# A change to a kernel

A Trainium2 kernel in raw Bass. Each change is traced through the code before it is run; then its result is given, and at the end why.

## The inputs

From the reference program:

~~~python
kernel_name = 'mk_xattn_ffn_d1_seqx_r2_a8d380'
~~~

The reference program's inputs, by name, type and shape:

~~~text
x: float32 [2, 1024, 2048]
ctx_4096: float32 [2, 2048, 2048]
L0_xattn_x1_scale: float32 [1]
L0_xattn_x1_zp: float32 [1]
L0_xattn_x2_scale: float32 [1]
L0_xattn_x2_zp: float32 [1]
L0_ffn_gate: float32 [8, 16]
L0_ffn_kernel: float32 [2048, 2048]
L0_ffn_bias: float32 [2048]
L0_ffn_lora_A: float32 [16, 32, 2048]
L0_ffn_lora_B: float32 [16, 2048, 32]
L0_ffn_lora_A_shared: float32 [32, 2048]
L0_ffn_lora_B_shared: float32 [2048, 32]
~~~

## The kernel

This version passes the check below. Parts that the changes do not touch are left out, as marked.

~~~python
from contextlib import ExitStack
import concourse.bass as bass
from concourse import mybir
F32 = mybir.dt.float32
F16 = mybir.dt.float16
BF16 = mybir.dt.bfloat16
I32 = mybir.dt.int32
I16 = mybir.dt.int16
ALU = mybir.AluOpType
ACT = mybir.ActivationFunctionType
AX = mybir.AxisListType
RED = bass.bass_isa.ReduceOp
P = 128
ROUND = 1.5 * 2.0 ** 23
CENTRE = 127.0
ONES = 2.0 ** 5
COL_SCALE = 2.0 ** -16
EPS = 1e-5
Y_SCALE = 2.0 ** 9
A_TOP = 2.0 ** 3
P_SCALE = 2.0 ** -9
# ... lines 22 to 24 left out
def build(nc, x, ctx_in, par, w, bias, lora_a, lora_b, lora_as, lora_bs, out):
    NBATCH, TOK, D = x.shape
    KT = D // P
    TILES = TOK // P
    NW = 512
    NBLK = D // NW
    NG = 4
    GU = KT // NG
    NGATE = par.shape[1] - 4
    RANK = lora_bs.shape[0]
    NQ = lora_a.shape[2]
    GPB = NGATE // NBATCH
    GT = TOK // GPB
    TPG = GT // P
    RQ = RANK // NQ
    GQ = RQ * NGATE
# ... lines 41 to 51 left out
    with ExitStack() as es:
        def sb(name, shape, dt):
            return es.enter_context(nc.sbuf_tensor(name, shape, dt))
        def sem(name):
            return es.enter_context(nc.semaphore(name))
        x2 = sb("x2", [P, TILES, D], F32)
# ... lines 58 to 60 left out
        xn = sb("xn", [P, D], F32)
# ... lines 62 to 64 left out
        bias_sb = sb("bias_sb", [P, NW], F32)
# ... lines 66 to 69 left out
        psum = es.enter_context(nc.psum_tensor("psum", [P, 8, NW], F32))
        lhs_q = lhs[:, 0, :, :].bitcast(BF16)
        ring_q = ring[:, :, :, :, :].bitcast(BF16)
        hl_q = hl[:, :, :].bitcast(BF16)
        ring_i = ring[:, :, :, :, :].bitcast(I16)
# ... lines 75 to 80 left out
        col_parts = bias_sb[:, :].bitcast(F16).rearrange("p (h n) -> p h n", h=2)
        qfold = xn[:, D // 2 + NW:D].bitcast(F16).rearrange("p (h n) -> p h n", h=2)
        low = lhs[:, 1, :, :].rearrange("p k t -> p (k t)").bitcast(F32)
        hl32 = hl[:, :, :].rearrange("p h d -> p (h d)").bitcast(F32)
        KC = KT // NBLK
        def slot(c):
            return low[:, c * D:(c + 1) * D]
        def la_slot(c):
# ... lines 89 to 97 stand in the diff
        a_part = halves[4:6] + halves[0:2]
        b_part = a_part
        a_gates = slot(2).rearrange("p (g k r) -> p g k r", g=GPB, k=KT)
        a_f16 = slot(3).bitcast(F16).rearrange("p (n k m) -> p n k m", n=2, k=KT)
# ... lines 102 to 107 stand in the diff
            return slot(g % 2)
        ident = bias_sb[:, 0:P]
        S1, Z1, S2, Z2 = [pats_sb[:, i:i + 1] for i in range(4)]
# ... lines 111 to 116 left out
        (SP0, SP1, SP2, SP3, IS1, IS2, S12, SPARE, D2S, KD, T0, T1, MX_A, MX_W, MX_B, PW_A, PW_W, PW_B,
# ... lines 118 to 120 left out
        RSUM = sc[:, RSUM0:RSUM0 + TILES]
# ... lines 122 to 127 left out
        MV2 = sc[:, 80:84].rearrange("p (i m) -> p i m", i=2)
        VEPS2, ROOT2, RSTD2, T2 = [sc[:, 84 + 2 * i:86 + 2 * i] for i in range(4)]
        SCALE1, SHIFT1 = 92, 96
        AMX = sc[:, 112:112 + 4]
        NEG_HALF = sc[:, 104:106]
        def pair_cols(first, p):
            return sc[:, first + 2 * (p % 2):first + 2 * (p % 2) + 2]
        def tile_col(first, t):
            return sc[:, first + t % 4:first + t % 4 + 1]
        SUMS = TILES - 3
# ... lines 138 to 146 left out
        var_ready = sem("var_ready")
        rooted = sem("rooted")
# ... lines 149 to 154 stand in the diff
        dve_rows = sem("dve_rows")
        head_in = [sem("head_in0"), sem("head_in1")]
        head_act = sem("head_act")
# ... lines 158 to 162 left out
        q_turned = [sem(f"q_turned{n}") for n in range(TILES)]
# ... lines 164 to 167 left out
        chain = sem("chain")
        par_in = sem("par_in")
        consts = sem("consts")
        pats = sem("pats")
        gmat_in = sem("gmat_in")
        w_peaks = sem("w_peaks")
        la_in = [sem(f"la_in{n}") for n in range(NBLK)]
# ... lines 175 to 179 left out
        a_peaks = sem("a_peaks")
        sh_again = sem("sh_again")
        ag_dram = [sem(f"ag_dram{n}") for n in range(NBLK)]
# ... lines 183 to 188 left out
        red_in = sem("red_in")
        red_out = sem("red_out")
# ... lines 191 to 197 stand in the diff
        folded = sem("folded")
        summed = sem("summed")
# ... lines 200 to 261 left out
        @block.sync
        def _(sp):
# ... lines 264 to 270 stand in the diff
                sp.wait_ge(y_lo, b * TILES + t + 1)
                if t == 0:
# ... lines 273 to 275 left out
            def load_ctx(b, j, gs):
                for g in gs:
                    i = grp1(b, j, g)
                    if j or g >= 2:
                        sp.wait_ge(act_conv, act1(b, j, g) - 1)
                    if b == 0 and j == 1 and g < 2:
                        sp.wait_ge(act_conv, g + 1)
                    elif b:
                        sp.wait_ge(converted, i - 1)
                    sp.dma_start(stage[:, i % 2, :, :], ctx_v[b, j, g]).then_inc(stage_in[i % 2], 16)
# ... lines 286 to 288 left out
            def load_gates(b):
                if b == 0:
                    for n in range(NBLK):
                        sp.wait_ge(ag_dram[n], 16)
                    sp.wait_ge(be_full, 6)
# ... lines 294 to 297 left out
            def load_first_w(g):
                if g < 2:
                    sp.wait_ge(be_full, 2 + 2 * g)
                else:
                    sp.wait_ge(w_peaks, g - 1)
# ... lines 303 to 314 stand in the diff
            load_lora_b(0)
            load_ctx(0, 1, [2])
            load_lora_b(1)
            load_ctx(0, 1, [3])
            load_lora_b(2)
            load_lora_b(3)
            load_ctx(0, 2, [0, 1])
            load_gates(0)
            load_ctx(0, 2, [2, 3])
            load_first_w(0)
            load_first_w(1)
            load_ctx(0, 3, [0, 1])
# ... lines 327 to 330 left out
            def turn_next(b, t):
# ... lines 332 to 336 left out
                sp.dma_start_transpose(lhs_q[:, :, t * P:(t + 1) * P], q_scratch[t]).then_inc(turned[t % 2], 16)
            def ctx_block(b, j):
                for g in range(NG):
                    sp.wait_ge(act_conv, j * NG + (act1(b, 0, g) - 1))
                    h = grp1(b, 0, g) % 2
                    sp.dma_start(stage[:, h, :, :], ctx_v[b][bass.ds(j, 1), g].rearrange("a p u n -> p (a u) n")).then_inc(
                        stage_in[h], 16)
# ... lines 344 to 424 left out
        def _(pool):
            def load_x(tiles):
                for t in tiles:
# ... lines 428 to 457 stand in the diff
                               a_part[c].rearrange("p (g k r) -> p g k r", g=NGATE, k=KC)).then_inc(ag_dram[c], 16)
            def load_next_x(b, t):
                pool.wait_ge(q_rows, t + SUMS * b)
# ... lines 461 to 465 left out
            def load_residual(b, j):
                pool.wait_ge(stored, 16 * (blk2(b, 0) - (0 if j == NBLK - 1 else 1)) * TILES)
                pool.dma_start(x2[:, :, j * NW:(j + 1) * NW],
                               x_tok[b][:, :, j * NW:(j + 1) * NW]).then_inc(res_in[j], 16)
# ... lines 470 to 473 left out
            def add_bias(b, j, bb, reg):
# ... lines 475 to 479 left out
                pool.dma_start(bias_sb[:, :], bias_row[:, bass.ds(j * NW, NW)].to_broadcast([P, NW])).then_inc(bias_in, 16)
                pool.wait_ge(bias_in, (bb + 1) * 16)
                for t in range(TILES):
                    if not reg:
                        pool.wait_ge(normed2, b * TILES + t + 1)
                    v = x2[:, t, bass.ds(j * NW, NW)]
                    pool.tensor_tensor(v, v, bias_sb[:, :], ALU.add).then_inc(biased, 1)
            def store(b, j, bk, tiles=range(TILES)):
                for t in tiles:
                    pool.wait_ge(evicted, bk * TILES + t + 1)
                    pool.sem_inc(go, 1)
                    pool.dma_start(out_v[b][:, t, bass.ds(j, 1), :].rearrange("p a n -> p (a n)"),
                                   x2[:, t, bass.ds(j * NW, NW)]).then_inc(stored, 16)
            bias_row = bias.rearrange("(a n) -> a n", a=1)
            for b in range(NBATCH):
                if b == 0:
# ... lines 496 to 502 stand in the diff
                    largest(2, MX_B, PW_B)
                    store_a(b)
# ... lines 505 to 535 left out
                for t in range(TILES):
                    pool.wait_ge(evicted, blk(b, 1, NBLK - 1) * TILES + t + 1)
                    pool.dma_start(out_v[b][:, t, NBLK - 1, :], x2[:, t, (NBLK - 1) * NW:D]).then_inc(stored, 16)
            pool.wait_ge(stored, 16 * NBATCH * NBLK * TILES)
        @block.scalar
        def _(act):
            def root(b, ph, t):
# ... lines 543 to 564 stand in the diff
                act.activation(hl_q[:, h, :], xn[:, :], ACT.Identity, bias=ROUND_BACK,
                               accum_out=sc[:, bass.ds(t + RSUM0, 1)]).then_inc(q_rows, 1)
                act.wait_ge(q_rows, t + SUMS * b + 1)
                act.sem_inc(go_act, 1)
                act.dma_start(q_scratch[bass.ds(t, 1), :, :].rearrange("a p d -> p (a d)"),
                              hl_q[:, h, :]).then_inc(turned[h], 16)
# ... lines 571 to 577 stand in the diff
                    act.wait_ge(bg_dram[2], 16)
                act.activation(hl[:, 0, :], xn[:, :], ACT.Copy).then_inc(y_hi, 1)
            def conv_ctx(b, j, g, n_in):
                i = grp1(b, j, g)
# ... lines 582 to 589 stand in the diff
                act.activation(ring_i[:, g, 0, :, :].rearrange("p (h u) n -> p h (u n)", h=2), head_buf(g), ACT.Relu,
                               bias=Z2, scale=IS2).then_inc(head_act, 1)
            def conv_w(j, g, i, n_in, freed):
# ... lines 593 to 596 left out
                act.activation(ring[:, g, 0, :, :], stage[:, i % 2, :, :], ACT.Copy, scale=of_block(CW0, j)).then_inc(act_conv, 1)
            def conv_b(j, h, i, n_in, freed):
# ... lines 599 to 602 left out
                act.activation(b_st[:, 2 * h:2 * h + 2, :], stage[:, i % 2, 0:2, :], ACT.Copy, scale=of_block(CB0, j)).then_inc(act_conv, 1)
# ... lines 604 to 626 left out
            def ctx_block(b, j, gs=range(NG)):
                for g in gs:
                    conv_ctx(b, j, g, in_ctx(b, j, g))
# ... lines 630 to 640 left out
            def product_p(b, g):
# ... lines 642 to 644 left out
                act.activation(p_st[:, g, 0, :], psum[:, bank, GT:2 * GT], ACT.Copy,
                               scale=P_SCALE).then_inc(p_hi, 1)
            def a_eff_out(k):
                c = k // KC
                act.wait_ge(pa_full, k + 1)
# ... lines 650 to 657 stand in the diff
                               ACT.Copy).then_inc(pa_act, 1)
            def shared_hi(b):
                if b:
                    act.wait_ge(sh_again, 16)
                else:
                    act.wait_ge(a_scale, 1)
                    act.wait_ge(sh_in, 16)
                    act.wait_ge(be_full, 8)
                act.wait_ge(ag_in, 16 * (b + 1))
                for n in range(2):
                    last = act.activation(a_f16[:, n, :, RANK:R2], ash(b), ACT.Copy, scale=SA)
                last.then_inc(a_hi, 1)
            def gate_hi(b, g):
# ... lines 671 to 693 stand in the diff
                    act.wait_ge(csum_full, n + 1)
                    if b and j < 2:
                        act.wait_ge(biased, b * NBLK * TILES)
                    act.activation(col_parts[:, n % 2, :], psum[:, CB, :], ACT.Copy, scale=D1).then_inc(col_hi, 1)
                def row_term(t, first, last):
                    v = x2[:, t, first * NW:last * NW]
                    act.activation(v, v, ACT.Identity, bias=RC[:, t:t + 1]).then_inc(with_row, 1)
                def row_terms(first, last):
                    for t in range(TILES):
                        row_term(t, first, last)
# ... lines 704 to 715 stand in the diff
                        row_term(t, 0, 1)
                    for c in range(NBLK):
# ... lines 718 to 726 stand in the diff
                    column(0)
                    ctx_block(b, 1, [1])
                    act.wait_ge(res_in[0], 16)
                    row_terms(0, 1)
                    ctx_block(b, 1, [2, 3])
# ... lines 732 to 738 stand in the diff
                        act.wait_ge(res_in[j], 16)
                        row_terms(j, j + 1)
# ... lines 741 to 744 left out
                    if j < NBLK - 1:
                        ctx_block(b, j + 1, [2, 3])
# ... lines 747 to 785 left out
        def _(pe):
# ... lines 787 to 789 left out
            def group1(j, t, g):
                for u in range(GU):
                    k = g * GU + u
                    last = pe.matmul(psum[:, t, :], lhs_q[:, k, t * P:(t + 1) * P], ring_q[:, g, j % 2, u, :],
                                     start=(k == 0), stop=False)
                if g < NG - 1 and t == TILES - 1:
                    last.then_inc(ring_free, 1)
            def ring_ready(b, j, g):
                if b == 0 and j == 0 and g >= 2:
                    pe.wait_ge(head_conv, g - 1)
                else:
                    pe.wait_ge(converted, grp1(b, j, g) + 1)
            def column_sum(b, j):
                n = b * NBLK + j
                if n:
# ... lines 805 to 814 stand in the diff
                                             start=(g == 0 and u == 0), stop=(g == NG - 1 and u == GU - 1))
                    last.then_inc(csum_full, 1)
            def column_term(b, j, tiles):
                n = b * NBLK + j
                pe.wait_ge(col_ready, n + 1)
                for t in tiles:
                    pe.matmul(psum[:, t, :], ones[:, :], col_parts[:, n % 2, :], start=False, stop=True).then_inc(psum_full, 1)
            def tile_start(b, j, t):
                if j == 0:
# ... lines 824 to 833 stand in the diff
                for kk in range(KC):
                    bank = (c * KC + kk) % TILES
                    if c < 2:
                        pe.wait_ge(evicted, bank + 1)
                    else:
                        pe.wait_ge(pa_act, (c - 2) * KC + kk + 1)
                    for q in range(NQ):
                        last = pe.matmul(psum[:, bank, q * GQ:(q + 1) * GQ], la_slot(c)[:, q, kk * P:(kk + 1) * P], gmat,
                                         start=True, stop=True)
                    last.then_inc(pa_full, 1)
            def b_effective(n):
# ... lines 845 to 847 left out
                pe.wait_ge(pa_act, 2 * KC + n + 1)
                for h in range(2):
# ... lines 850 to 869 stand in the diff
                    b_effective(n)
            def first_by_tile(b, j):
                tail = 2 if j == NBLK - 1 else 0
                for t in range(TILES - tail):
                    tile_start(b, j, t)
                    for g in range(NG):
                        if t == 0:
                            ring_ready(b, j, g)
                        group1(j, t, g)
# ... lines 879 to 902 left out
            def base_group(t, g):
                for u in range(GU):
                    kk = g * GU + u
# ... lines 906 to 909 left out
                    last = pe.matmul(psum[:, t, :], lo, ring[:, g, 0, u, :], start=False, stop=False)
                if g == NG - 1:
                    last.then_inc(base_done, 1)
                elif t == TILES - 1:
                    last.then_inc(ring_free, 1)
# ... lines 915 to 919 left out
            def lora_in(b, g):
# ... lines 921 to 924 left out
                for kk in range(KT):
                    for h in range(2):
                        last = pe.matmul(psum[:, bank, 0:GT], a_st[:, kk, :], lhs[:, h, kk, g * GT:(g + 1) * GT],
# ... lines 928 to 986 left out
        def _(dve):
            steps = [0]
            def then(ins, lap=None):
                steps[0] += 1
                ins.then_inc(chain, 1)
                dve.wait_ge(chain, steps[0] if lap is None else lap + steps[0])
            dve.wait_ge(par_in, 16)
            then(dve.memset(ROUND_BACK, -(ROUND + CENTRE)))
            then(dve.memset(ONE, 1.0))
            then(dve.reciprocal(IS1, S1))
            then(dve.reciprocal(IS2, S2))
            then(dve.tensor_tensor(S12, S1, S2, ALU.mult))
            then(dve.tensor_scalar(T0, Z1, -1.0, CENTRE, ALU.mult, ALU.add))
            then(dve.tensor_scalar(T1, Z2, -1.0, CENTRE, ALU.mult, ALU.add))
            then(dve.tensor_scalar(D1, T0, COL_SCALE, None, ALU.mult))
            then(dve.tensor_tensor(D2S, T1, S12, ALU.mult))
# ... lines 1003 to 1009 stand in the diff
                                  gate_p.unsqueeze(1).to_broadcast([P, RQ, NGATE]), ALU.mult).then_inc(gmat_in, 1)
            def statistics(tiles, lap=None, first=0):
                for c, part in list(enumerate(tiles))[first:]:
                    last = dve.bn_stats(stats[:, 0, c, :], part)
                then(last, lap)
# ... lines 1015 to 1017 left out
                dve.tensor_scalar(VEPS, MV[:, 1:2], EPS, None, ALU.add).then_inc(var_ready, 1)
            def inverse_root(m, factor, lap=None):
                dve.wait_ge(rooted, m + 1)
                then(dve.reciprocal(RSTD, ROOT), lap)
                then(dve.tensor_scalar(T0, RSTD, RSTD, VEPS, ALU.mult, ALU.mult), lap)
                then(dve.tensor_scalar(T0, T0, -0.5, 1.5, ALU.mult, ALU.add), lap)
                then(dve.tensor_scalar(RSTD, RSTD, T0, factor, ALU.mult, ALU.mult), lap)
            def norm_next(b, t, lap=None):
                dve.wait_ge(x_in[0], t * 16 + 16 * (1 + 1))
                statistics([xn[:, c * NW:(c + 1) * NW] for c in range(NBLK)], lap)
                inverse_root(t + norm_no(b, 0, 0), 1.0, lap)
# ... lines 1029 to 1060 stand in the diff
                dve.tensor_scalar(RC, RSUM, D2S, KD, ALU.mult, ALU.add).then_inc(rows_ready, 1)
            def column_low(b, j):
                n = b * NBLK + j
                v = col_parts[P // 2:P, n % 2, :]
                dve.wait_ge(col_hi, n + 1)
                dve.scalar_tensor_tensor(out=v, in0=psum[P // 2:P, CB, :], scalar=D1[P // 2:P, :], in1=v,
                                         op0=ALU.mult, op1=ALU.subtract).then_inc(col_ready, 1)
            def ctx_group(b, j, g):
                dve.wait_ge(act_conv, act1(b, j, g) + 1)
                dve.tensor_scalar(ring_q[:, g, j % 2, :, :], ring_i[:, g, j % 2, :, :], 255.0, -CENTRE,
                                  ALU.min, ALU.add).then_inc(converted, 1)
                if b or j:
                    add_group(b, j, g)
            def head_group(g):
                dve.wait_ge(head_act, g - 1)
                dve.tensor_scalar(ring_q[:, g, 0, :, :], ring_i[:, g, 0, :, :], 255.0, -CENTRE,
                                  ALU.min, ALU.add).then_inc(head_conv, 1)
            def add_group(b, j, g):
                n = b * NBLK + j
                m = n - 1
# ... lines 1081 to 1088 stand in the diff
                                      ALU.add).then_inc(grouped, 1)
                if g == NG - 1:
                    dve.wait_ge(grouped, (m + 1) * (NG - 1))
                    dve.tensor_tensor(qsum[:, 0:2 * NW], qsum[:, 0:2 * NW], qsum[:, 2 * NW:4 * NW],
                                      ALU.add).then_inc(folded, 1)
                    dve.wait_ge(folded, m + 1)
                    dve.tensor_tensor(qfold[:, n % 2, :], qsum[:, 0:NW], qsum[:, NW:2 * NW], ALU.add).then_inc(summed, 1)
            def w_group(b, j, g):
# ... lines 1097 to 1099 left out
                dve.scalar_tensor_tensor(out=ring[:, g, 1, :, :], in0=stage[:, half_w(b, g), :, :], scalar=of_block(CW0, j),
                                         in1=ring[:, g, 0, :, :], op0=ALU.mult, op1=ALU.subtract).then_inc(converted, 1)
            def b_pair(b, j, h):
                dve.wait_ge(act_conv, act_b(b, j, h) + 1)
                v = b_st[R2:P, 2 * h:2 * h + 2, :]
                dve.scalar_tensor_tensor(out=v, in0=stage[R2:P, half_b(b, j, h), 0:2, :], scalar=of_block(CB0, j)[R2:P, :],
                                         in1=v, op0=ALU.mult, op1=ALU.subtract).then_inc(converted, 1)
            def evict1(b, j, t):
# ... lines 1108 to 1110 left out
                dve.scalar_tensor_tensor(out=v, in0=psum[:, t, :], scalar=S12, in1=v,
                                         op0=ALU.mult, op1=ALU.add).then_inc(evicted, 1)
# ... lines 1113 to 1116 left out
            def late_stats2(b, t, first=NBLK - 1):
                dve.wait_ge(evicted, blk(b, 0, NBLK - 1) * TILES + t + 1)
                for c in range(first, NBLK):
                    last = dve.bn_stats(stats[:, t % 2, c, :], x2[:, t, c * NW:(c + 1) * NW])
                then(last)
                then(dve.bn_aggr(MV, stats[:, t % 2, :, :]))
                dve.tensor_scalar(VEPS, MV[:, 1:2], EPS, None, ALU.add).then_inc(var_ready, 1)
            def stats2(b, t):
                late_stats2(b, t, 0)
            def norm2(b, t):
                inverse_root(norm_no(b, 1, t), Y_SCALE)
                dve.tensor_scalar(xn[:, :], x2[:, t, :], MV[:, 0:1], RSTD, ALU.subtract, ALU.mult).then_inc(normed2, 1)
            def low2(b, t):
                n = b * TILES + t
# ... lines 1131 to 1138 stand in the diff
            def evict2(b, j, t):
                cols = bass.ds(j * NW, NW)
                dve.wait_ge(psum_full, (blk(b, 1, 0) + j) * TILES + t + 1)
                dve.wait_ge(biased, (blk2(b, 0) + j) * TILES + t + 1)
                v = x2[:, t, cols]
                dve.scalar_tensor_tensor(out=v, in0=psum[:, t, :], scalar=of_block(INVS0, j), in1=v,
                                         op0=ALU.mult, op1=ALU.add).then_inc(evicted, 1)
            def product_p(b, g):
# ... lines 1147 to 1149 left out
                then(dve.tensor_copy(p_part[:, g, :], psum[R2:P, bank, 0:GT]))
                for h in range(2):
                    last = dve.tensor_tensor(psum[h * R2:(h + 1) * R2, bank, GT:2 * GT], psum[0:R2, bank, 0:GT],
                                             p_part[:, g, :], ALU.add)
                last.then_inc(p_sum, 1)
                dve.wait_ge(p_sum, n + 1)
                dve.wait_ge(p_hi, n + 1)
                dve.scalar_tensor_tensor(out=p_st[:, g, 1, :], in0=psum[:, bank, GT:2 * GT],
                                         scalar=P_SCALE, in1=p_st[:, g, 0, :],
                                         op0=ALU.mult, op1=ALU.subtract).then_inc(p_ready, 1)
# ... lines 1160 to 1199 left out
            def peak_a(c):
                dve.wait_ge(pa_act, (c + 1) * KC)
                dve.tensor_reduce(AMX[:, c:c + 1], a_part[c], AX.X, ALU.max, apply_absolute_value=True).then_inc(a_peaks, 1)
            def peaks_a():
                dve.wait_ge(sh_in, 16)
                then(dve.tensor_reduce(MX_A, ash(0), AX.XY, ALU.max, apply_absolute_value=True))
                dve.wait_ge(a_peaks, NBLK)
# ... lines 1207 to 1213 stand in the diff
                for c in range(NBLK):
                    peak_b(c)
                dve.wait_ge(bsh_in, 16)
                dve.tensor_reduce(BMX[:, NBLK:NBLK + 1], bsh, AX.X, ALU.max, apply_absolute_value=True).then_inc(peaks, 1)
                dve.wait_ge(peaks, NBLK + 1)
                dve.tensor_reduce(MX_B, BMX, AX.X, ALU.max).then_inc(red_in, 1)
            def power_a():
# ... lines 1221 to 1223 left out
                then(dve.tensor_scalar(SA, SA, A_TOP, None, ALU.mult))
                dve.reciprocal(ISA, SA).then_inc(a_scale, 1)
            def shared_low(b):
                dve.wait_ge(a_hi, b * (GPB + 1) + 1)
                for n in range(2):
                    last = dve.scalar_tensor_tensor(out=a_f16[:, n, :, R2 + RANK:2 * R2], in0=ash(b), scalar=SA,
                                                    in1=a_f16[:, n, :, RANK:R2], op0=ALU.mult, op1=ALU.subtract)
                last.then_inc(a_lo, 1)
            def gate_low(b, g):
                dve.wait_ge(a_hi, b * (GPB + 1) + g + 2)
                dve.scalar_tensor_tensor(out=a_f16[:, g % 2, :, R2:R2 + RANK], in0=a_gates[:, g, :, :],
                                         scalar=SA, in1=a_f16[:, g % 2, :, 0:RANK],
                                         op0=ALU.mult, op1=ALU.subtract).then_inc(a_lo, 1)
# ... lines 1237 to 1253 left out
            def max_of_first_w(g):
                dve.wait_ge(w_in[g % 2], 16 * (g // 2 + 1))
                dve.tensor_reduce(WMX[:, g:g + 1], w_first(g), AX.X, ALU.max, apply_absolute_value=True).then_inc(w_peaks, 1)
            def all_of_w(j):
# ... lines 1258 to 1264 left out
                dve.tensor_reduce(MX_W, WMX, AX.X, ALU.max).then_inc(red_in, 1)
            SCALE_STEPS = 7
            def product_scale(j, lap=None):
# ... lines 1268 to 1273 left out
                then(dve.tensor_scalar(PW_W, PW_W, Y_SCALE * W_TOP, None, ALU.mult), lap)
                then(dve.tensor_tensor(SS, PW_B, PW_W, ALU.min), lap)
                then(dve.tensor_scalar(of_block(CW0, j), SS, 1.0 / Y_SCALE, None, ALU.mult), lap)
# ... lines 1277 to 1312 stand in the diff
            for b in range(NBATCH):
                for j in range(NBLK - 1):
# ... lines 1315 to 1452 left out
~~~

## The check

Each version is built for the chip and then run in the instruction-level simulator with its race detector on. The run must end, and the outputs must be finite and agree with the reference within bounds. A version can fail by a data race, a semaphore race, a deadlock, NaN or inf, wrong values, a read of memory that it has not written, or a refusal by the build. The simulator fills memory that was never written with NaN and refuses most reads of bytes that still belong to an earlier tile. The race detector takes semaphore waits and drains, with what follows from them, as order. Queue order serves between TensorE's matmuls and transposes, except in the row-tile case below; on another engine it does not order a compute instruction's write after an earlier compute instruction's read, whatever the distance. It also counts as data races, when nothing orders them, two engines on one PSUM bank and 32-partition quadrant, reads included; two matmuls from different row tiles of one tiling mode into one bank and quadrant; and two Pool instructions in which different Q7 cores both read or both write the same 16 partitions, the cores being counted from each operand's start partition. A wait on an engine's compute instruction covers its earlier compute instructions. Most reads of SBUF or PSUM bytes last written under another tensor's name are refused, padding included.

## Change 1, to the kernel above

~~~diff
--- before.py
+++ after.py
@@ -89,9 +89,9 @@
             return slot(c).rearrange("p (q i) -> p q i", q=NQ)
         lb_slot = la_slot
         halves = [v[:, h * D // 2:(h + 1) * D // 2] for v in (hl32, xn[:, :], ap_st[:, :]) for h in range(2)]
-        QS = len(halves)
-        q_slots = [v.bitcast(BF16) for v in halves]
-        q_ints = [v.bitcast(I16) for v in halves]
+        PT = TILES // 2
+        q_slots = [v.bitcast(BF16) for v in halves] + [ring_q[:, g, 1, :, :].rearrange("p u n -> p (u n)") for g in range(2)]
+        q_ints = [v.bitcast(I16) for v in halves] + [ring_i[:, g, 1, :, :].rearrange("p u n -> p (u n)") for g in range(2)]
         spare_q = b_st[:, :, :].rearrange("p g n -> p (g n)").bitcast(BF16)
         def head_buf(g):
             return ring32[:, 2 * (g - 2):2 * (g - 1), 1, :, :].rearrange("p g u n -> p g (u n)")
@@ -102,6 +102,11 @@
         bst32 = b_st[:, :, :].rearrange("p g n -> p (g n)").bitcast(F32)
         bsh = bst32[:, KT * RANK:2 * KT * RANK]
         ones_b = bias_sb[:, P:P + P // 2].bitcast(BF16)
+        ident_b = bias_sb[:, P + P // 2:2 * P].bitcast(BF16)
+        def turn_bank(h):
+            return psum[:, PT + 2 * h:PT + 2 * h + 2, :].rearrange("p b (k i) -> p (b k) i", i=P)
+        def turn_cols(t, h):
+            return lhs_q[:, h * KT // 2:(h + 1) * KT // 2, t * P:(t + 1) * P]
         def ash(b):
             return (slot(0) if b else bst32)[:, 0:KT * RANK].rearrange("p (k r) -> p k r", k=KT)
         def w_first(g):
@@ -149,6 +154,12 @@
         normed = sem("normed")
         relued = sem("relued")
         rounded = sem("rounded")
+        ident_ready = sem("ident_ready")
+        turn_full = sem("turn_full")
+        turn_low = sem("turn_low")
+        turn_high = sem("turn_high")
+        be_act = sem("be_act")
+        be_dve = sem("be_dve")
         pair_var = sem("pair_var")
         pair_root = sem("pair_root")
         q_rows = sem("q_rows")
@@ -191,7 +202,6 @@
         a_dram = [sem("a_dram0"), sem("a_dram1")]
         peaks = sem("peaks")
         be_full = sem("be_full")
-        be_out = sem("be_out")
         bg_dram = [sem(f"bg_dram{n}") for n in range(NBLK)]
         scales = sem("scales")
         grouped = sem("grouped")
@@ -264,7 +274,7 @@
             sp.dma_start(pats_sb[:, 0:4 + NGATE], par).then_inc(par_in, 16)
             def turn_q(t):
                 sp.wait_ge(rounded, t + 1)
-                sp.dma_start_transpose(lhs_q[:, :, t * P:(t + 1) * P], q_slots[t % QS]).then_inc(q_turned[t], 16)
+                sp.dma_start_transpose(lhs_q[:, :, t * P:(t + 1) * P], q_slots[t]).then_inc(q_turned[t], 16)
             def turn_y(b, t):
                 sp.wait_ge(y_hi, b * TILES + t + 1)
                 sp.dma_start_transpose(lhs[:, 0, :, t * P:(t + 1) * P], hl[:, 0, :]).then_inc(turned[0], 16)
@@ -303,12 +313,9 @@
                 sp.dma_start(w_first(g), w_v[0, g].rearrange("p u n -> p (u n)")).then_inc(w_in[g % 2], 16)
             sp.wait_ge(x_in[1], 16)
             load_ctx(0, 0, [0, 1])
-            for t in range(6):
+            load_ctx(0, 1, [0, 1])
+            for t in range(PT, TILES):
                 turn_q(t)
-            load_ctx(0, 1, [0])
-            turn_q(6)
-            turn_q(7)
-            load_ctx(0, 1, [1])
             sp.wait_ge(q_rows, SUMS)
             sp.dma_start(ash(0), lora_as).then_inc(sh_in, 16)
             sp.dma_start(bsh, lora_bs.rearrange("r (a o) -> (r a) o", a=P // RANK)).then_inc(bsh_in, 16)
@@ -428,30 +435,38 @@
                     pool.dma_start(x2[:, t, :], x_tile[0, t]).then_inc(x_in[t], 16)
             def load_head(g):
                 pool.dma_start(head_buf(g), ctx_v[0, 0, g].rearrange("p (h u) n -> p h (u n)", h=2)).then_inc(head_in[g - 2], 16)
+            def root_one(i):
+                pool.wait_ge(pair_var, i + 1)
+                pool.tensor_tensor(ROOT2[:, i:i + 1], VEPS2[:, i:i + 1], NEG_HALF[:, i:i + 1], ALU.pow).then_inc(pair_root, 1)
             def root_pair(p):
-                pool.wait_ge(pair_var, p + 1)
+                pool.wait_ge(pair_var, p + 2)
                 pool.tensor_tensor(ROOT2, VEPS2, NEG_HALF, ALU.pow).then_inc(pair_root, 1)
             load_x(range(4))
-            pool.memset(NEG_HALF, -0.5).then_inc(pats, 1)
+            pool.memset(ident, 0.0).then_inc(pats, 1)
             pool.wait_ge(pats, 1)
-            root_pair(0)
-            load_head(2)
-            load_x([4])
-            load_head(3)
-            load_x([5])
-            pool.memset(ones_b[:, :], ONES).then_inc(pats, 1)
-            root_pair(1)
-            load_x([6, 7])
-            for c in range(NBLK):
-                pool.dma_start(la_slot(c), lora_a[c]).then_inc(la_in[c], 16)
-            pool.memset(ident, 0.0).then_inc(pats, 1)
-            pool.wait_ge(pats, 3)
             pool.affine_select(out=ident, in_=ident, compare_op=ALU.not_equal, fill=1.0, base=0,
                                pattern=[[-1, P]], channel_multiplier=1).then_inc(pats, 1)
             pool.memset(g_pad, 0.0).then_inc(pats, 1)
+            pool.memset(NEG_HALF, -0.5).then_inc(pats, 1)
+            pool.memset(ones_b[:, :], ONES).then_inc(pats, 1)
             pool.memset(ones[:, :], ONES).then_inc(pats, 1)
+            pool.wait_ge(pats, 4)
+            root_one(0)
+            load_head(2)
+            root_one(1)
+            load_head(3)
+            load_x([4, 5])
+            root_pair(1)
+            load_x([6, 7])
+            def load_lora_a(c):
+                pool.dma_start(la_slot(c), lora_a[c]).then_inc(la_in[c], 16)
             root_pair(2)
+            load_lora_a(0)
             root_pair(3)
+            load_lora_a(1)
+            for c in range(2, NBLK):
+                pool.wait_ge(q_turned[TILES - 4 + c], 16)
+                load_lora_a(c)
             def store_a_part(c):
                 pool.wait_ge(pa_act, (c + 1) * KC)
                 pool.dma_start(ag_scratch[:, :, c * KC:(c + 1) * KC, :],
@@ -496,7 +511,8 @@
                     for c in range(NBLK):
                         store_a_part(c)
                     for c in range(NBLK):
-                        pool.wait_ge(be_out, 2 * (c + 1))
+                        pool.wait_ge(be_act, c + 1)
+                        pool.wait_ge(be_dve, c + 1)
                         pool.dma_start(bg_rows[:, :, c * NW:(c + 1) * NW],
                                        b_part[c].rearrange("p (q o) -> p q o", q=NQ // 2)).then_inc(bg_dram[c], 16)
                     largest(1, MX_A, PW_A)
@@ -543,22 +559,23 @@
                 act.wait_ge(var_ready, norm_no(b, ph, t) + 1)
                 act.activation(ROOT, VEPS, ACT.Sqrt).then_inc(rooted, 1)
             def relu_rows(t):
-                act.wait_ge(normed, t // 2 + 1)
-                if t >= QS:
-                    act.wait_ge(q_rows, t - QS + 1)
-                    act.wait_ge(q_turned[t - QS], 16)
-                act.activation(q_ints[t % QS], x2[:, t, :], ACT.Relu, bias=tile_col(SHIFT1, t),
+                act.wait_ge(normed, t + 1 if t < 2 else t // 2 + 2)
+                act.activation(q_ints[t], x2[:, t, :], ACT.Relu, bias=tile_col(SHIFT1, t),
                                scale=tile_col(SCALE1, t)).then_inc(relued, 1)
+            def turn_out(t, hs):
+                for h in hs:
+                    act.wait_ge(turn_full, 2 * t + h + 1)
+                    act.activation(turn_cols(t, h), turn_bank(h), ACT.Copy).then_inc(turn_high if h else turn_low, 1)
             def sum_rows(t):
                 act.wait_ge(rounded, t + 1)
                 if t:
                     act.wait_ge(q_rows, t)
-                act.activation(spare_q, q_slots[t % QS], ACT.Identity,
+                act.activation(spare_q, q_slots[t], ACT.Identity,
                                accum_out=RSUM[:, t:t + 1]).then_inc(q_rows, 1)
             def quantise_next(b, t, h, read):
                 act.wait_ge(var_ready, t + norm_no(b, 0, 0) + 1)
                 act.activation(ROOT, VEPS, ACT.Sqrt).then_inc(rooted, 1)
-                act.wait_ge(normed, t + TILES * b - TILES // 2 + 1)
+                act.wait_ge(normed, t + TILES * b - TILES // 2 + 2)
                 act.activation(xn[:, :], xn[:, :], ACT.Relu, bias=Z1, scale=IS1).then_inc(relued, 1)
                 act.wait_ge(rounded, t + TILES * b + 1)
                 act.wait_ge(turned[h], read)
@@ -571,7 +588,7 @@
             def split_hi(b, t):
                 act.wait_ge(normed2, b * TILES + t + 1)
                 if t == 0 and b == 0:
-                    act.wait_ge(q_turned[6], 16)
+                    act.wait_ge(turn_full, 2 * PT)
                 else:
                     act.wait_ge(turned[0], turns2(b, t - 1, 0) if t else turns1(b, TILES - 2))
                 if b == 0 and t == 0:
@@ -582,8 +599,11 @@
                 act.wait_ge(stage_in[i % 2], n_in)
                 if b or j >= 2:
                     act.wait_ge(*ctx_freed(b, j, g))
-                if b == 0 and j == 1:
-                    act.wait_ge(head_act, 2)
+                if b == 0 and j == 1 and g >= 2:
+                    act.wait_ge(head_act, g - 1)
+                elif b == 0 and j == 1:
+                    act.wait_ge(q_turned[6 + g], 16)
+                    act.wait_ge(dve_rows, 2 + g)
                 act.activation(ring_i[:, g, j % 2, :, :], stage[:, i % 2, :, :], ACT.Relu, bias=Z2, scale=IS2).then_inc(act_conv, 1)
             def conv_head(g):
                 act.wait_ge(head_in[g - 2], 16)
@@ -650,8 +670,9 @@
                 if k % KC == 0:
                     if c < 2:
                         act.wait_ge(q_rows, SUMS)
-                    act.wait_ge(dve_rows, TILES - SUMS)
-                    act.wait_ge(q_turned[4 + c], 16)
+                    act.wait_ge(dve_rows, 1)
+                    if c < 2:
+                        act.wait_ge(q_turned[4 + c], 16)
                 act.activation(a_part[c].rearrange("p (g k r) -> p g k r", g=NGATE, k=KC)[:, :, k % KC, :].rearrange(
                                    "p g (q r) -> p q r g", q=NQ),
                                psum[:, k % TILES, 0:NQ * GQ].rearrange("p (q r g) -> p q r g", q=NQ, g=NGATE),
@@ -671,23 +692,27 @@
                 if g >= 2:
                     act.wait_ge(a_dram[g % 2], 16 * (b * (GPB // 2) + g // 2))
                 act.activation(a_f16[:, g % 2, :, 0:RANK], a_gates[:, g, :, :], ACT.Copy, scale=SA).then_inc(a_hi, 1)
-            def b_eff_out(n):
-                c = n // 2
-                act.wait_ge(be_full, n + 1)
-                if n % 2 == 0:
-                    act.wait_ge(ag_dram[c], 16)
-                    act.wait_ge(a_peaks, c + 1)
-                act.activation(b_part[c][:, n % 2 * NW:(n % 2 + 1) * NW], psum[:, n, :], ACT.Copy).then_inc(be_out, 1)
+            def b_eff_out(c):
+                act.wait_ge(be_full, 2 * c + 1)
+                act.wait_ge(ag_dram[c], 16)
+                act.wait_ge(a_peaks, c + 1)
+                act.activation(b_part[c][:, 0:NW], psum[:, 2 * c, :], ACT.Copy).then_inc(be_act, 1)
             act.wait_ge(consts, 1)
             act.activation(ROOT, ONE, ACT.Sqrt)
             relu_rows(0)
             relu_rows(1)
-            ctx_block(0, 0, [0, 1])
-            conv_head(2)
-            conv_head(3)
+            turn_out(0, range(2))
+            ctx_block(0, 0, [0])
+            turn_out(1, range(2))
+            ctx_block(0, 0, [1])
             relu_rows(2)
             relu_rows(3)
-            relu_rows(4)
+            turn_out(2, [0])
+            conv_head(2)
+            turn_out(3, [0])
+            conv_head(3)
+            for t in range(PT, TILES):
+                relu_rows(t)
             for b in range(NBATCH):
                 def column(j):
                     n = b * NBLK + j
@@ -704,12 +729,7 @@
                 if b == 0:
                     act.wait_ge(gmat_in, 1)
                     column(0)
-                    relu_rows(5)
-                    sum_rows(0)
-                    sum_rows(1)
-                    relu_rows(6)
-                    relu_rows(7)
-                    for t in range(2, SUMS):
+                    for t in range(SUMS):
                         sum_rows(t)
                     act.wait_ge(rows_ready, b + 1)
                     for t in range(TILES):
@@ -718,9 +738,13 @@
                         for k in range(c * KC, (c + 1) * KC):
                             a_eff_out(k)
                         ctx_block(b, 1, [c])
-                    for n in range(8):
-                        row_term(n, 1, NBLK)
-                        b_eff_out(n)
+                    for c in range(NBLK):
+                        b_eff_out(c)
+                        if c:
+                            row_term(c - 1, 1, NBLK)
+                    column(1)
+                    for t in range(NBLK - 1, TILES):
+                        row_term(t, 1, NBLK)
                 else:
                     act.wait_ge(rows_ready, b + 1)
                     ctx_block(b, 1, [0])
@@ -732,7 +756,8 @@
                 for j in range(1, NBLK):
                     if j < NBLK - 1:
                         ctx_block(b, j + 1, [0])
-                    column(j)
+                    if b or j > 1:
+                        column(j)
                     if j < NBLK - 1:
                         ctx_block(b, j + 1, [1])
                     if b:
@@ -805,10 +830,10 @@
                     pe.wait_ge(summed, n)
                     bank_free(blk(b, 0, j), CB)
                     if n == 1:
-                        pe.wait_ge(be_out, 8)
+                        pe.wait_ge(be_dve, NBLK)
                     pe.matmul(psum[:, CB, :], ones[:, :], qfold[:, n % 2, :], start=True, stop=True).then_inc(csum_full, 1)
                 else:
-                    pe.wait_ge(pats, 2)
+                    pe.wait_ge(pats, 5)
                     for g in range(NG):
                         for u in range(GU):
                             last = pe.matmul(psum[:, CB, :], ones_b[:, :], ring_q[:, g, 0, u, :],
@@ -824,10 +849,14 @@
                     if b:
                         pe.wait_ge(turned[t % 2], turns1(b, t))
                     else:
-                        pe.wait_ge(q_turned[t], 16)
+                        if t < PT:
+                            pe.wait_ge(turn_low, t + 1)
+                            pe.wait_ge(turn_high, t + 1)
+                        else:
+                            pe.wait_ge(q_turned[t], 16)
                 bank_free(blk(b, 0, j), t)
                 if b == 0 and j == 1:
-                    pe.wait_ge(be_out, t + 1)
+                    pe.wait_ge(be_dve if t % 2 else be_act, t // 2 + 1)
             def a_effective(c):
                 pe.wait_ge(gmat_in, 1)
                 pe.wait_ge(la_in[c], 16)
@@ -850,20 +879,44 @@
                     last = pe.matmul(psum[:, n, :], g_pad[:, (1 - h) * GQ:(3 - h) * GQ], lb_slot(c)[:, 2 * (n % 2) + h, :],
                                      start=(h == 0), stop=(h == 1))
                 last.then_inc(be_full, 1)
+            def turn(t):
+                if t == 0:
+                    pe.wait_ge(ident_ready, 1)
+                pe.wait_ge(rounded, t + 1)
+                for h in range(2):
+                    if t:
+                        pe.wait_ge(turn_high if h else turn_low, t)
+                    for k in range(KT // 2):
+                        kk = h * KT // 2 + k
+                        last = pe.matmul(turn_bank(h)[:, k, :], q_slots[t][:, kk * P:(kk + 1) * P], ident_b,
+                                         start=True, stop=True)
+                    last.then_inc(turn_full, 1)
             def first_block():
-                for g in range(NG):
+                turn(0)
+                turn(1)
+                for g in range(2):
                     ring_ready(0, 0, g)
                     for t in range(2):
                         if g == 0:
                             tile_start(0, 0, t)
                         group1(0, t, g)
+                turn(2)
+                turn(3)
+                for t in range(2, PT):
+                    tile_start(0, 0, t)
+                    for g in range(2):
+                        group1(0, t, g)
+                for g in range(2, NG):
+                    ring_ready(0, 0, g)
+                    for t in range(PT):
+                        group1(0, t, g)
                 column_sum(0, 0)
                 pe.wait_ge(pats, 6)
-                for t in range(2, TILES):
+                for t in range(PT, TILES):
                     tile_start(0, 0, t)
                     for g in range(NG):
                         group1(0, t, g)
-                    column_term(0, 0, range(t + 1) if t == 2 else [t])
+                    column_term(0, 0, range(t + 1) if t == PT else [t])
                 for c in range(NBLK):
                     a_effective(c)
                 for n in range(8):
@@ -1003,7 +1056,7 @@
             dve.tensor_scalar(KD, T0, D2S, float(D), ALU.mult, ALU.mult).then_inc(consts, 1)
             dve.wait_ge(consts, 1)
             def lora_pattern():
-                dve.wait_ge(pats, 5)
+                dve.wait_ge(pats, 3)
                 then(dve.tensor_reduce(eye, ident.rearrange("p (n r) -> p r n", r=RQ), AX.X, ALU.add))
                 dve.tensor_tensor(gmat.rearrange("p (r g) -> p r g", g=NGATE),
                                   eye.unsqueeze(2).to_broadcast([P, RQ, NGATE]),
@@ -1029,32 +1082,40 @@
                 dve.tensor_scalar(xn[:, :], xn[:, :], MV[:, 0:1], RSTD, ALU.subtract, ALU.mult).then_inc(normed, 1)
                 dve.wait_ge(relued, t + TILES * b + 1)
                 dve.tensor_scalar(xn[:, :], xn[:, :], 255.0, ROUND, ALU.min, ALU.add).then_inc(rounded, 1)
-            def stats1(t):
+            def stats1(t, parts=range(NBLK)):
                 dve.wait_ge(x_in[t], 16)
-                for c in range(NBLK):
+                for c in parts:
                     last = dve.bn_stats(stats[:, t % 2, c, :], x2[:, t, c * NW:(c + 1) * NW])
-                then(last)
-            def variance_pair(p):
-                for i in range(2):
+                if NBLK - 1 in parts:
+                    then(last)
+            def variance(tiles):
+                i0, i1 = tiles[0] % 2, tiles[-1] % 2 + 1
+                for i in range(i0, i1):
                     then(dve.bn_aggr(MV2[:, i, :], stats[:, i, :, :]))
-                dve.tensor_scalar(VEPS2, MV2[:, :, 1], EPS, None, ALU.add).then_inc(pair_var, 1)
-            def scale_pair(p):
-                dve.wait_ge(pair_var, p + 1)
-                dve.wait_ge(pair_root, p + 1)
-                then(dve.tensor_tensor(T2, ROOT2, ROOT2, ALU.mult))
-                then(dve.tensor_tensor(T2, T2, VEPS2, ALU.mult))
-                then(dve.tensor_scalar(T2, T2, -0.5, 1.5, ALU.mult, ALU.add))
-                scale, shift = pair_cols(SCALE1, p), pair_cols(SHIFT1, p)
-                then(dve.scalar_tensor_tensor(out=scale, in0=ROOT2, scalar=IS1, in1=T2, op0=ALU.mult, op1=ALU.mult))
-                then(dve.tensor_tensor(T2, MV2[:, :, 0], scale, ALU.mult))
-                dve.tensor_scalar(shift, T2, -1.0, Z1, ALU.mult, ALU.add).then_inc(normed, 1)
-                dve.wait_ge(normed, p + 1)
+                dve.tensor_scalar(VEPS2[:, i0:i1], MV2[:, i0:i1, 1], EPS, None, ALU.add).then_inc(pair_var, 1)
+            def scale_rows(tiles, n):
+                i0, i1 = tiles[0] % 2, tiles[-1] % 2 + 1
+                p = tiles[0] // 2
+                root, veps, t2 = ROOT2[:, i0:i1], VEPS2[:, i0:i1], T2[:, i0:i1]
+                dve.wait_ge(pair_var, n + 1)
+                dve.wait_ge(pair_root, n + 1)
+                then(dve.tensor_tensor(t2, root, root, ALU.mult))
+                then(dve.tensor_tensor(t2, t2, veps, ALU.mult))
+                then(dve.tensor_scalar(t2, t2, -0.5, 1.5, ALU.mult, ALU.add))
+                scale, shift = pair_cols(SCALE1, p)[:, i0:i1], pair_cols(SHIFT1, p)[:, i0:i1]
+                then(dve.scalar_tensor_tensor(out=scale, in0=root, scalar=IS1, in1=t2, op0=ALU.mult, op1=ALU.mult))
+                then(dve.tensor_tensor(t2, MV2[:, i0:i1, 0], scale, ALU.mult))
+                dve.tensor_scalar(shift, t2, -1.0, Z1, ALU.mult, ALU.add).then_inc(normed, 1)
+                dve.wait_ge(normed, n + 1)
             def round1(t):
                 dve.wait_ge(relued, t + 1)
-                dve.tensor_scalar(q_slots[t % QS], q_ints[t % QS], 255.0, -CENTRE, ALU.min, ALU.add).then_inc(rounded, 1)
+                dve.tensor_scalar(q_slots[t], q_ints[t], 255.0, -CENTRE, ALU.min, ALU.add).then_inc(rounded, 1)
+            def turn_out(t):
+                dve.wait_ge(turn_full, 2 * t + 2)
+                dve.tensor_copy(turn_cols(t, 1), turn_bank(1)).then_inc(turn_high, 1)
             def sum_rows(t):
                 dve.wait_ge(rounded, t + 1)
-                dve.tensor_reduce(RSUM[:, t:t + 1], q_slots[t % QS], AX.X, ALU.add).then_inc(dve_rows, 1)
+                dve.tensor_reduce(RSUM[:, t:t + 1], q_slots[t], AX.X, ALU.add).then_inc(dve_rows, 1)
             def row_terms(b):
                 dve.wait_ge(q_rows, SUMS + b * TILES)
                 dve.wait_ge(dve_rows, TILES - SUMS)
@@ -1081,8 +1142,7 @@
                 if g:
                     dve.wait_ge(converted, grp1(b, j, g) + 1)
                     if n == 1 and g == 1:
-                        for h in range(2):
-                            dve.wait_ge(q_turned[2 + h], 16)
+                        dve.wait_ge(turn_full, 2 * PT)
                     if g > 1:
                         dve.wait_ge(grouped, m * (NG - 1) + g - 1)
                     dve.tensor_tensor(qsum4, ring_q[:, 0, j % 2, :, :] if g == 1 else qsum4, ring_q[:, g, j % 2, :, :],
@@ -1131,8 +1191,7 @@
                 dve.wait_ge(y_hi, n + 1)
                 if n == 0:
                     dve.wait_ge(bg_dram[3], 16)
-                if n == 0:
-                    dve.wait_ge(q_turned[7], 16)
+                    dve.wait_ge(turn_full, 2 * PT)
                 else:
                     dve.wait_ge(turned[1], turns2(b, t - 1, 1) if t else turns1(b, TILES - 1))
                 dve.tensor_tensor(hl[:, 1, :], xn[:, :], hl[:, 0, :], ALU.subtract).then_inc(y_lo, 1)
@@ -1207,7 +1266,11 @@
                 then(dve.tensor_reduce(T0, AMX, AX.X, ALU.max))
                 dve.tensor_tensor(MX_A, MX_A, T0, ALU.max).then_inc(red_in, 1)
             def peak_b(c):
-                dve.wait_ge(be_out, 2 * (c + 1))
+                dve.wait_ge(be_full, 2 * c + 2)
+                dve.wait_ge(ag_dram[c], 16)
+                dve.tensor_copy(b_part[c][:, NW:2 * NW], psum[:, 2 * c + 1, :]).then_inc(be_dve, 1)
+                dve.wait_ge(be_act, c + 1)
+                dve.wait_ge(be_dve, c + 1)
                 dve.tensor_reduce(BMX[:, c:c + 1], b_part[c], AX.X, ALU.max,
                                   apply_absolute_value=True).then_inc(peaks, 1)
             def peaks_b():
@@ -1277,36 +1340,45 @@
                 then(dve.tensor_tensor(of_block(CB0, j), SS, ISA, ALU.mult), lap)
                 dve.reciprocal(of_block(INVS0, j), SS).then_inc(scales, 1)
                 dve.wait_ge(scales, j + 1)
+            dve.wait_ge(pats, 2)
+            dve.tensor_copy(ident_b[:, :], ident).then_inc(ident_ready, 1)
+            lora_pattern()
             stats1(0)
-            stats1(1)
-            variance_pair(0)
-            stats1(2)
-            scale_pair(0)
+            variance([0])
+            stats1(1, range(2))
+            scale_rows([0], 0)
+            stats1(1, range(2, NBLK))
+            variance([1])
+            round1(0)
+            stats1(2, range(2))
+            scale_rows([1], 1)
+            stats1(2, range(2, NBLK))
+            round1(1)
             stats1(3)
-            variance_pair(1)
-            round1(0)
-            round1(1)
-            scale_pair(1)
+            variance([2, 3])
             ctx_group(0, 0, 0)
+            scale_rows([2, 3], 2)
+            ctx_group(0, 0, 1)
             stats1(4)
-            ctx_group(0, 0, 1)
-            stats1(5)
+            round1(2)
+            stats1(5, range(2))
+            round1(3)
+            turn_out(2)
+            stats1(5, range(2, NBLK))
             head_group(2)
+            turn_out(3)
+            variance([4, 5])
             head_group(3)
-            variance_pair(2)
-            round1(2)
-            scale_pair(2)
-            round1(3)
             stats1(6)
+            scale_rows([4, 5], 3)
+            stats1(7)
+            variance([6, 7])
             round1(4)
-            stats1(7)
-            variance_pair(3)
-            lora_pattern()
+            scale_rows([6, 7], 4)
             round1(5)
-            column_low(0, 0)
-            scale_pair(3)
             round1(6)
             round1(7)
+            column_low(0, 0)
             for t in range(SUMS, TILES):
                 sum_rows(t)
             LAP = 6 * LNB + SCALE_STEPS
~~~

### Trace

1. Inventory, in diff order.
- `q_slots` grow to eight: six halves plus `ring_q[:, g, 1]`, g = 0, 1. `ident_b` is bias_sb columns 192:256. `turn_bank(h)` is PSUM banks 4,5 or 6,7.
- New semaphores are ident_ready, turn_full, turn_low, turn_high, be_act and be_dve; be_out goes.
- SP transposes tiles 4..7 only. Pool setup is reordered, with single roots for tiles 0 and 1.
- ACT: relu_rows waits, turn_out, conv_ctx waits, a_eff_out and split_hi waits, b_eff_out for even banks, column(1) earlier.
- PE: turn, first_block, new waits. DVE: lora_pattern first, split statistics, turn_out, odd-bank copies in peak_b.

2. Shapes. With D=2048, TILES=8, KT=16, two banks hold 8 blocks of 128 fp32. `turn_cols(t, h)` is [P, 8, 128], equal to `turn_bank(h)`. The matmul `q_slots[t][:, kk*P:...]` against `ident_b` gives q[tok, kk*128+i] at partition i, column tok. Each output is 128 columns in one bank, both operands bf16. `start=True` on each clears only written bits, and nothing accumulates there, so earlier blocks' data stays, as the Trainium skill's PSUM page says of first_mm. Centred values are small integers, exact in bf16.

3. Are the constants ready? Pool's pats: ident memset 1, affine 2, g_pad 3, NEG_HALF 4, ones_b 5, ones 6. DVE waits 2 before copying ident and 3 before gmat; Pool waits 4 before a root; PE waits 5 for ones_b and 6 for ones. Columns 128:192 and 192:256 do not overlap. column(0) overwrites columns 0:256 through col_parts, after `gmat_in` (DVE reads of ident) and csum_full (all earlier PE reads of ident_b).

4. Root counts. pair_var is 1, 2, 3, 4, 5 for [0], [1], [2,3], [4,5], [6,7]. root_one waits 1, 2; root_pair(1..3) waits 3, 4, 5. scale_rows n=0..4 waits n+1. For [1], i0:i1 is 1:2; for pairs 0:2. Could `variance([2,3])` overwrite VEPS2 or MV2 still read? scale_rows([1],1) ends with chain waits and normed, so those reads are complete. stats halves are rewritten only after bn_aggr's chain wait: stats1(2) after variance([0]), stats1(3) after variance([1]), stats1(6) after variance([4,5]).

5. SCALE1 reuse. scale_rows([4,5],3) rewrites the columns of tiles 0,1; round1(1) had waited relued 2. scale_rows([6,7],4) rewrites those of 2,3; round1(3) had waited relued 4. relu_rows waits 1, 2, 3, 3, 4, 4, 5, 5, matching. For b=1, t=0 quantise_next waits 8-4+2=6, five plus one.

6. Slots 6 and 7 against head_buf. head_buf(2) covers ring g=0,1 half 1, the same bytes. relu_rows(6) writes there after conv_head(2) read it, both on ACT, where queue order is insufficient. relu_rows(6) waits normed 5; DVE produced that after head_group(2) and head_group(3), which wait head_act 1 and 2. That orders it.

7. conv_ctx(0,1,2) writes ring[:,2,1], inside head_buf(3), yet now waits only `head_act >= g - 1` = 1. Does conv_head(3)'s read race? ACT previously waited normed 4 in relu_rows(4), and scale_rows([4,5],3) follows head_group(3)'s head_act 2 wait. The weaker wait is therefore covered transitively.

8. conv_ctx(0,1,0/1) overwrites slots 6/7. The DMA reads end by q_turned[6+g]; DVE sums of tiles 5, 6, 7 give dve_rows 1, 2, 3, and the waits are 2 and 3. Both readers are covered.

9. Turning order. PE turn(t), t>0, waits turn_low/turn_high >= t before rewriting a half. turn_low comes from ACT four times. turn_high comes from ACT for 0,1 and DVE for 2,3. Can those increments swap? DVE's third needs turn_full 6, issued after PE waited turn_high 2, so no. ACT reading 4,5 and DVE reading 6,7 share no bank; PE accumulates in 0..3. Tiles 2,3 start after both counts reach t+1. Before column_sum and tiles 4..7, tile_start(3) has waited turn_low 4 and turn_high 4, freeing all turn banks.

10. Deadlock in the head. DVE round1(0) needs relu 0 (normed 1). ACT turn_out(0) needs PE turn(0), which needs rounded 1. DVE ctx_group(0,0,0) needs ACT's first conversion, after turn_out(0); ctx_group(0,0,1) follows turn_out(1), needing rounded 2, already given. DVE turn_out(2) needs turn_full 6: PE's groups 0,1 have converted 1,2, and rounded 3 precedes. PE turn(3) h=0 needs turn_low 3 from ACT's `turn_out(2, [0])`, which needs turn_full 5. DVE turn_out(3) needs its own turn_high 3. SP loads (0,1,0/1) wait act_conv 1, 2, then turn_q(4) waits rounded 5. Pool's late lora loads wait q_turned 6, 7, needed by neither transpose. No cycle appears.

11. Reuse of old slots. a_part[0,1] are slots 4,5: q_rows 5, dve_rows 1 and q_turned[4+c] cover readers. a_part[2,3] are slots 0,1: PE's turn reads precede pa_full, ACT sums precede q_rows 5. In add_group, turn_full 8 covers PE reads of xn slots, and act_conv covers ACT's earlier sums. split_hi and low2 have the same turn_full 8 plus bg_dram. No printed wait on q_turned[0..3] remains.

12. B effective. ACT empties bank 2c, DVE bank 2c+1, into different columns; 1024 fp32 fit. tile_start picks be_act for even and be_dve for odd tiles, t//2+1, matching. The maximum and the store wait both counts. Does DVE's write follow its own peak_a read? peaks_a waits a_peaks 4; largest(1) takes MX_A and largest(2) MX_B, which puts peaks_a before peaks_b. column_sum n=1 waits be_dve 4, sufficient if CB is an odd bank such as 7; CB's definition is left out.

13. Could the move of half the eviction to DVE close a cycle? Pool stores B before `largest(1, MX_A, PW_A)`, so DVE must not call power_a before peaks_b; nor, since column_sum n=1 waits be_dve 4, column_low(0,1) or evict1(0,1,·). Those calls lie in left-out lines. ACT's earlier column(1) follows all b_eff_out calls, so peaks_b can still finish.

14. Weighing. No printed line gives a failure. The riskiest new access is relu_rows(6) over head_buf(2), closed by `dve.wait_ge(head_act, g - 1)` before normed 5. The residual risk is the hidden DVE order around peaks_b and the value of CB. The forecast is a pass.

Verdict before the run: it passes the check (chance of passing: 79 in 100).

### Result

The version passed the check. It also gave the right result on a Trainium2 chip.

## Why change 1 passed

A near version failed with a data race:

~~~text
RaceCondition: Single-core race (core 0)
READ(xn) without proper synchronization with prior op WRITE(xn) which is Activation instruction #116, but this READ is only synchronized with Activation instructions through #115.
Prior Instruction I-1401 : ACT Activation wait:S[normed]>=R[Activation_tmp_1398] out=[dt.float32@xn_set:[[2048, 128], [1, 2048]]] in=[dt.float32@xn_set:[[2048, 128], [1, 2048]], dt.float32@pats_sb_set+1:[[212, 128], [1, 1]], dt.float32@sc_set+4:[[116, 128], [1, 1]], 0] func=ActivationFunctionType.Relu  update:S[relued]++1
[cut]
~~~

From that version to this one:

~~~diff
--- before.py
+++ after.py
@@ -576,5 +576,5 @@
                 act.wait_ge(var_ready, t + norm_no(b, 0, 0) + 1)
                 act.activation(ROOT, VEPS, ACT.Sqrt).then_inc(rooted, 1)
-                act.wait_ge(normed, t + TILES * b - TILES // 2 + 1)
+                act.wait_ge(normed, t + TILES * b - TILES // 2 + 2)
                 act.activation(xn[:, :], xn[:, :], ACT.Relu, bias=Z1, scale=IS1).then_inc(relued, 1)
                 act.wait_ge(rounded, t + TILES * b + 1)
~~~

The case could most easily have broken in the cumulative count on `normed`. Tiles 0 and 1 are now scaled one at a time and the other six in three pairs. The first pass therefore leaves `normed` at 5, where four pairs left 4.

`norm_next` for b=1, t=0 raises it to 6. The line `act.wait_ge(normed, t + TILES * b - TILES // 2 + 2)` asks for 0 + 8 - 4 + 2 = 6, so the in-place Relu on `xn` follows the DVE normalisation of `xn`.

The near version ended in `+ 1` and asked for 5, already reached before that normalisation. The message names the Relu as Activation #116, writing `xn` and waiting on `normed`. It says that the READ is synchronized only through #115. The READ is likely the `tensor_scalar` in `norm_next`: it follows `inverse_root`, whose `dve.wait_ge(rooted, m + 1)` is met by the Sqrt issued just before the Relu. Sqrt before read is ordered; read against Relu is not.

The rule comes from the message and the stated check: two engines' accesses to the same bytes, one of them a write, need a semaphore order. A wait met by an earlier increment gives none. What the near version does on a chip is not run.

The trace in hindsight. The forecast was right. Step 5 decided it: "t=0 quantise_next waits 8-4+2=6, five plus one" is the exact count that the near version misses. It gave the number without saying that 5 would leave the Relu on `xn` unordered against the DVE read, and step 14 ranked `relu_rows(6)` over `head_buf(2)` as riskier. That access is closed as stated: it waits for `normed` 5, which follows `head_group(2)` and `head_group(3)`.

Steps 12 and 13 rested on left-out lines, the definition of `CB` and the DVE order around `peaks_b`. The pass settles both for the simulator, and the right chip result shows no hang there.

To carry over. When a change splits or merges the steps that increment a cumulative semaphore, recount every later wait that carries the old total as a constant, including those for the next batch. A wait one too low is met by an earlier increment and orders nothing for the new access.
